# A change to a kernel

A Trainium2 kernel in raw Bass. Each change is traced through the code before it is run; then its result is given, and at the end why.

## The inputs

From the reference program:

~~~python
kernel_name = 'mk_early_fusion_d1_tok_img4096_r4_d1d05e'
~~~

The reference program's inputs, by name, type and shape:

~~~text
x: float32 [16, 128, 64, 2]
txt: float32 [16, 32, 1024]
L0_tok_log_dt: float32 [128]
L0_tok_B: float32 [128, 64, 2]
L0_tok_inv_A_real: float32 [128, 64]
L0_tok_A_imag: float32 [128, 64]
L0_attn_weight: float32 [1024, 1024]
L0_attn_mask: int32 [1024, 1024]
L0_ffn_gate: float32 [8, 16]
L0_ffn_kernel: float32 [1024, 1024]
L0_ffn_bias: float32 [1024]
L0_ffn_lora_A: float32 [16, 32, 1024]
L0_ffn_lora_B: float32 [16, 1024, 32]
L0_ffn_lora_A_shared: float32 [32, 1024]
L0_ffn_lora_B_shared: float32 [1024, 32]
~~~

## The kernel

This version passes the check below. Parts that the changes do not touch are left out, as marked.

~~~python
import math
from contextlib import ExitStack
import concourse.bass as bass
from concourse import mybir
def build_fusion_layer(
    nc: bass.Bass,
    x: bass.AP,
    txt: bass.AP,
    log_dt: bass.AP,
    B: bass.AP,
    inv_A_real: bass.AP,
    A_imag: bass.AP,
    attn_w: bass.AP,
    attn_mask: bass.AP,
    gate: bass.AP,
    ffn_w: bass.AP,
    bias: bass.AP,
    lora_A: bass.AP,
    lora_B: bass.AP,
    lora_A_shared: bass.AP,
    lora_B_shared: bass.AP,
    out: bass.AP,
):
    F32, F32R, I32 = mybir.dt.float32, mybir.dt.float32r, mybir.dt.int32
    ALU, ACT, AX = mybir.AluOpType, mybir.ActivationFunctionType, mybir.AxisListType
    P = 128
    CH, H, N, _ = x.shape
    _, TXT, D = txt.shape
    ROWS = H + TXT
    NB, NLORA = gate.shape
    RANK = lora_A.shape[1]
    KC = D // P
    HALF = D // 2
    GR = 32
    NT = CH * GR // P
    CPT = CH // NT
    HBLK = H // GR
    GROUPS = HBLK + 1
    STEP, NA = P, D // P
    NB0, NB1 = 8, 16
    HS = GR // NT
    NE = NB0 + NB1 + NA
    GP = P // RANK
    NG = NLORA // GP
    LR = 3 * RANK
    LK = LR + 1
    OPB = D // P
    EPS = 1e-5
    MAGIC = 1.5 * 2.0 ** 23
    TWO_PI = 6.283185
    PI_1, PI_2, PI_3 = 6.28125, 1.93500518798828125e-3, 3.0199157663e-7
    LN2_HI, LN2_LO = 0.693359375, -2.12194440e-4
    taps = nc.dram_tensor("taps", [H, CH, D], F32, kind="Internal").ap()
    mid = nc.dram_tensor("mid", [GROUPS, NT, P, D], F32, kind="Internal").ap()
    ctx = ExitStack()
    with ctx:
        def sem(name):
            return ctx.enter_context(nc.semaphore(name))
        KB = 1024
        base = 16512
        at = {"end": base}
        def place(name, shape, dt, offset):
            size = 4
            for n in shape[1:]:
                size *= n
            at["end"] = offset + size
            return nc.alloc_sbuf_tensor_at(name, shape, dt, offset=offset)
        def after(name, shape, dt):
            return place(name, shape, dt, (at["end"] + 31) // 32 * 32)
        W0 = base
        w1_hi = place("w1_hi", [P, KC, D], F32R, W0)
        w1_lo = after("w1_lo", [P, KC, D], F32R)
        b_hi = place("b_hi", [LK, NT, D], F32R, W0)
        b_lo = after("b_lo", [LK, NT, D], F32R)
        S0 = W0 + 64 * KB
        c_re = place("c_re", [P, H, CH], F32, S0)
        c_im = after("c_im", [P, H, CH], F32)
        modes = after("modes", [P, 6, H], F32)
        turn = after("turn", [P, GR, NE], F32)
        mag = after("mag", [P, GR, NE], F32)
        decay = after("decay", [P, GR, NE], F32)
        SN = 2 * NB0 + 2 * NB1 + 3 * NA
        wave = after("wave", [P, GR, SN], F32)
        fdec = after("fdec", [P, 2, GR, NA], F32)
        lead = after("lead", [P, 2, GR, NA], F32)
        lead2 = after("lead2", [P, 2, GR, NA], F32)
        right = [after(f"right{i}", [P, HS, STEP], F32) for i in range(2)]
        left = [after(f"left{i}", [P, HS, CH, NA], F32) for i in range(2)]
        ST = at["end"]
        rtmp = after("rtmp", [P, HS, STEP], F32)
        ltmp = after("ltmp", [P, HS, CH, NA], F32)
        SK = at["end"]
        kst = [after(f"kst{i}", [P, HS, STEP], F32) for i in range(2)]
        assert at["end"] <= S0 + 80 * KB, at["end"] - S0
        x_nat = place("x_nat", [P, CH, N, 2], F32, ST)
        x_dup = place("x_dup", [P, 2, CH, 2, N], F32, S0 + 31 * KB)
        modes_in = place("modes_in", [P, 6, 2, N], F32, S0 + 55 * KB)
        XW = N + 1
        par = place("par", [P, 24, XW], F32, SK)
        pint = after("pint", [P, XW], I32)
        b_nat = after("b_nat", [P, N, 2], F32)
        a_nat = place("a_nat", [P, NG, D], F32, S0)
        bl_by_o = place("bl_by_o", [P, NG, OPB, GP, RANK], F32, S0)
        bl_nat = after("bl_nat", [P, NLORA, OPB, RANK], F32)
        b_tr = after("b_tr", [P, NG, D], F32)
        g_mat = after("g_mat", [P, NG, NB * RANK], F32)
        as_nat = after("as_nat", [RANK, D], F32)
        bs_nat = after("bs_nat", [P, OPB, RANK], F32)
        g_sel = after("g_sel", [NLORA, NG, P], F32)
        g_col = after("g_col", [P, NG, NB], F32)
        gate_t = after("gate_t", [NLORA, NB], F32)
        assert at["end"] <= S0 + 64 * KB
        w2_hi = place("w2_hi", [P, KC, D], F32R, S0)
        w2_lo = after("w2_lo", [P, KC, D], F32R)
        w2_raw = place("w2_raw", [P, KC, D], F32, S0 + 32 * KB)
        b_full = place("b_full", [LK, NT, D], F32, S0 + 64 * KB)
        A0 = S0 + 80 * KB
        w_nat = [place(f"w_nat{i}", [P, D], F32, at_) for i, at_ in
                 enumerate((A0, A0 + 4 * KB, A0 + 8 * KB, S0 + 47 * KB))]
        m_nat = [place(f"m_nat{i}", [P, D], I32, at_) for i, at_ in
                 enumerate((A0 + 12 * KB, A0 + 16 * KB, A0 + 20 * KB, S0 + 51 * KB))]
        a_hi = place("a_hi", [P, KC, NT, LR], F32R, A0)
        a_lo = after("a_lo", [P, KC, NT, LR], F32R)
        h_t = [place("h_t0", [P, D], F32, A0 + 24 * KB)] + [after(f"h_t{i}", [P, D], F32) for i in (1, 2, 3)]
        d_t = after("d_t", [P, D], F32)
        d_hl = [after(f"d_hl{i}", [P, KC, 2, P], F32R) for i in range(2)]
        d_hi, d_lo = ([d[:, :, z, :] for d in d_hl] for z in range(2))
        ident = after("ident", [P, P], F32)
        blocks = after("blocks", [P, P], F32)
        msum = [after(f"msum{i}", [P, D // 32], F32) for i in range(2)]
        etab = after("etab", [P, 2, NE], F32)
        half_pi = after("half_pi", [P, 2], F32)
        stat = after("stat", [P, 2, 6], F32)
        mv = after("mv", [P, 2], F32)
        sc = after("sc", [P, 8], F32)
        assert at["end"] <= 229368, at["end"]
        etab_i = place("etab_i", [P, 2, NE], I32, SK + 7 * KB + 512)
        rank_id = place("rank_id", [P, RANK], F32, S0 + 63 * KB)
        own_rows = place("own_rows", [LR, P], F32, W0 + 32 * KB)
        ax_f = after("ax_f", [LR, P], F32)
        ax_g = after("ax_g", [LR, P], F32)
        ax_hi = [after(f"ax_hi{i}", [LK, P], F32R) for i in range(2)]
        ax_lo = [after(f"ax_lo{i}", [LK, P], F32R) for i in range(2)]
        def banks(name, n):
            return ctx.enter_context(nc.psum_tensor(name, [P, n * HALF], F32))
        acc = [banks(f"acc{i}", 2) for i in range(2)]
        tp = [banks(f"tp{i}", 1) for i in range(2)]
        side = [banks(f"side{i}", 1) for i in range(2)]
        dup_ok = sem("dup_ok")
        bl_ok = sem("bl_ok")
        const_ok = sem("const_ok")
        par_in = sem("par_in")
        x_in = sem("x_in")
        w_in = [sem(f"w_in{i}") for i in range(4)]
        h_in = [sem(f"h_in{i}") for i in range(4)]
        h_out = [sem(f"h_out{i}") for i in range(4)]
        own = sem("own")
# ... lines 158 to 161 left out
        turn1_ok, sin1_ok = sem("turn1_ok"), sem("sin1_ok")
        modes_ok, msum_ok = sem("modes_ok"), sem("msum_ok")
        bs_ok, mask_ok = sem("bs_ok"), sem("mask_ok")
        acc_free = sem("acc_free")
        tp_full = sem("tp_full")
        hi_ok = sem("hi_ok")
        lo_ok = sem("lo_ok")
        var_ok, sd_ok = sem("var_ok"), sem("sd_ok")
        d_ok = sem("d_ok")
        gemm_ok = sem("gemm_ok")
        tab_ok, wave_ok = sem("tab_ok"), sem("wave_ok")
        lead_ok, ltmp_ok = sem("lead_ok"), sem("ltmp_ok")
        rmul_ok, lmul_ok = sem("rmul_ok"), sem("lmul_ok")
        r_ok, l_ok = sem("r_ok"), sem("l_ok")
        k_ok, k_ev = sem("k_ok"), sem("k_ev")
        k_out = [sem(f"k_out{i}") for i in range(4)]
        gate_in = sem("gate_in")
        la_in, lb_in = sem("la_in"), sem("lb_in")
        sel_ok, col_ok, g_ok = sem("sel_ok"), sem("col_ok"), sem("g_ok")
        a_ps, a_hi_ok, a_lo_ok = sem("a_ps"), sem("a_hi_ok"), sem("a_lo_ok")
        bt_ps, bt_ev = sem("bt_ps"), sem("bt_ev")
        bm_ps, bm_ev = sem("bm_ps"), sem("bm_ev")
        w2_in, w2_hi_ok, w2_lo_ok = sem("w2_in"), sem("w2_hi_ok"), sem("w2_lo_ok")
        rows_ok = sem("rows_ok")
        b_hi_ok, b_lo_ok = sem("b_hi_ok"), sem("b_lo_ok")
        ax_ps, ax_f_ok, ax_hi_ok, ax_lo_ok = sem("ax_ps"), sem("ax_f_ok"), sem("ax_hi_ok"), sem("ax_lo_ok")
        WU = KC
        UNITS = ["w0", "w1", "t0", "w2", "w3", "t1", "w4", "w5", "w6", "w7"]
        def tile_unit(t):
            return UNITS.index(f"t{t}") if isinstance(t, int) and t < 2 else WU + t
        def weight_unit(i):
            return UNITS.index(f"w{i}")
        G1 = GROUPS * NT
        KU = 10
        def h_count(phase, m):
            if phase == 1:
                return 64 * m + 16
            return 64 * HBLK + 32 + 16 * m
        block = ctx.enter_context(nc.Block())
        @block.sync
        def _(sp):
            def load_w(i):
                sp.dma_start(m_nat[i % 4][:, :], attn_mask[i * P:(i + 1) * P, :]).then_inc(w_in[i % 4], 16)
                sp.dma_start(w_nat[i % 4][:, :], attn_w[i * P:(i + 1) * P, :]).then_inc(w_in[i % 4], 16)
            def load_text(s):
                sp.dma_start(h_t[s][:, :], txt[CPT * s:CPT * (s + 1), :, :].rearrange("c t d -> (c t) d"))\
                  .then_inc(h_in[s], 16)
            sp.dma_start(par[:, 0, 0:N], A_imag).then_inc(par_in, 16)
            sp.dma_start(par[:, 1, 0:N], inv_A_real).then_inc(par_in, 16)
            sp.dma_start(par[:, 1, N:XW], log_dt.rearrange("(h o) -> h o", o=1)).then_inc(par_in, 16)
            sp.dma_start(b_nat[:, :, :], B).then_inc(par_in, 16)
            load_w(0)
            load_w(1)
            load_text(0)
            load_w(2)
            load_w(3)
            sp.dma_start(x_nat[:, :, :, :], x.rearrange("c h n z -> h c n z")).then_inc(x_in, 16)
            load_text(1)
            for i in range(4, KC):
                sp.wait_ge(msum_ok, i - 3)
                sp.wait_ge(tp_full, 2 * weight_unit(i - 4) + 2)
                load_w(i)
            load_text(2)
            load_text(3)
            def store_taps(m, s):
                sp.wait_ge(k_ev, KU + 2 * (NT * m + s) + 2)
                sp.dma_start(taps[bass.ds(GR * m + HS * s, HS), :, :].rearrange("h c (a b) -> (c a) h b", b=STEP),
                             kst[s % 2][:, :, :]).then_inc(k_out[s], 16)
            def store_mid(m, s):
                sp.wait_ge(acc_free, NT * m + s + 1)
                sp.dma_start(mid[bass.ds(m, 1), s, :, :].rearrange("o p d -> (o p) d"), h_t[s][:, :])\
                  .then_inc(h_out[s], 16)
            def load_block(m, s):
                sp.wait_ge(h_out[s], 16 * (m + 1))
                for c in range(CPT):
                    sp.dma_start(h_t[s][c * GR:(c + 1) * GR, :],
                                 taps[bass.ds(GR * m, GR), CPT * s + c, :]).then_inc(h_in[s], 16)
            def load_mid(g, slot, s):
                sp.dma_start(h_t[s][:, :], mid[bass.ds(slot, 1), s, :, :].rearrange("o p d -> (o p) d"))\
                  .then_inc(h_in[s], 16)
            def block_io(m, lora):
                first = isinstance(m, int) and m == 0
                if first:
                    store_mid(m, 0)
                store_taps(m, 0)
                if first:
                    store_mid(m, 1)
                if not first:
# ... lines 250 to 275 left out
            block_io(HBLK - 1, True)
            last = HBLK
            store_mid(last, 0)
            store_mid(last, 1)
            sp.wait_ge(h_out[0], 16 * GROUPS)
            load_mid(0, 1, 0)
            sp.wait_ge(bm_ev, 4)
            sp.dma_start(w2_raw[:, :, :], ffn_w.rearrange("(k p) n -> p k n", p=P)).then_inc(w2_in, 16)
            for s in range(2, NT):
                store_mid(last, s)
                sp.wait_ge(h_out[s - 1], 16 * GROUPS)
                load_mid(0, 1, s - 1)
            sp.wait_ge(h_out[NT - 1], 16 * GROUPS)
            load_mid(0, 1, NT - 1)
            def store_out(g, s):
                sp.wait_ge(acc_free, G1 + NT * g + s + 1)
                for c in range(CPT):
                    sp.dma_start(out[CPT * s + c, bass.ds(GR * g, GR), :], h_t[s][c * GR:(c + 1) * GR, :])\
                      .then_inc(h_out[s], 16)
            def next_in(g, slot, s):
                sp.wait_ge(h_out[s], 16 * GROUPS + 64 * (g + 1))
                load_mid(g + 1, slot, s)
            def group_io(g, slot):
                for s in range(NT):
                    store_out(g, s)
                    if s:
                        next_in(g, slot, s - 1)
                next_in(g, slot, NT - 1)
            with sp.Fori(0, HBLK - 1) as g:
                group_io(g, g + 2)
# ... lines 306 to 310 left out
        def exp_parts(e, then, fused, src, w, k, r, p, two_k):
            then(e.tensor_scalar(k, src, 1.0 / math.log(2.0), MAGIC, ALU.mult, ALU.add))
            then(e.tensor_scalar(k, k, MAGIC, None, ALU.subtract))
            fused(r, k, -LN2_HI, src, ALU.mult, ALU.add, w)
            fused(r, k, -LN2_LO, r, ALU.mult, ALU.add, w)
            then(e.tensor_scalar(p, r, 1.0 / math.factorial(7), None, ALU.mult))
            for n in range(6, 0, -1):
                fused(p, p, 1.0 / math.factorial(n), r, ALU.add, ALU.mult, w)
            then(e.tensor_scalar(two_k, k, 127.0, 2.0 ** 23, ALU.add, ALU.mult))
        def over_e(ap, n):
            return ap.unsqueeze(2).to_broadcast([P, GR, n])
        def over_h(ap, n):
            return ap.unsqueeze(1).to_broadcast([P, GR, n])
        def raw_turns(e, m):
            for j, e0, n in ((0, 0, NB0), (1, NB0, NB1), (2, NB0 + NB1, NA)):
                ins = e.tensor_tensor(turn[:, :, e0:e0 + n], over_e(modes[:, j, bass.ds(GR * m, GR)], n),
                                      over_h(etab[:, 0, e0:e0 + n], n), ALU.mult)
            return ins
        def exponents(e, m):
            return e.tensor_tensor(decay[:, :, :], over_e(modes[:, 3, bass.ds(GR * m, GR)], NE),
                                   over_h(etab[:, 1, :], NE), ALU.mult)
        @block.gpsimd
        def _(pool):
            n_own = [0]
            def then(ins):
                n_own[0] += 1
                ins.then_inc(own_pool, 1)
                pool.wait_ge(own_pool, n_own[0])
            nc.gpsimd.memset(blocks[:, :], 0.0).then_inc(own_pool, 1)
            nc.gpsimd.memset(half_pi[:, 0:1], math.pi / 2)
# ... lines 341 to 351 left out
            G = nc.gpsimd
            A = lambda j: par[:, j, 0:N]
            def fused(dst, a, scalar, b, op0, op1, w=N):
                then(G.tensor_scalar(par[:, 20, 0:w], a, scalar, None, op0))
                then(G.tensor_tensor(dst, par[:, 20, 0:w], b, op1))
            def wrap(dst, src, tmp):
                then(G.tensor_scalar(tmp, src, MAGIC, MAGIC, ALU.add, ALU.subtract))
                then(G.tensor_tensor(dst, src, tmp, ALU.subtract))
            pool.wait_ge(exp_ok, 1)
            dt = par[:, 8, N:XW]
            then(G.tensor_tensor(A(14), A(8), A(8), ALU.mult))
# ... lines 363 to 371 left out
            wrap(A(4), A(6), A(5))
            G.tensor_copy(modes_in[:, 0, 0, :], A(4)).then_inc(turn1_ok, 1)
            for j, mul in ((1, NB0), (2, STEP)):
                then(G.tensor_scalar(A(6), A(4), float(mul), None, ALU.mult))
                wrap(modes_in[:, j, 0, :], A(6), A(5))
            G.tensor_copy(modes_in[:, 3, 0, :], A(9))
            exp_parts(G, then, fused, A(9), N, A(5), A(6), A(7), pint[:, 0:N])
            tk = pint[:, 0:N].bitcast(F32)
            then(G.tensor_tensor(A(11), A(7), tk, ALU.mult))
            fused(A(11), tk, -1.0, A(11), ALU.add, ALU.add)
            pool.wait_ge(sin1_ok, 1)
            fused(A(12), A(3), -2.0, A(3), ALU.mult, ALU.mult)
            fused(A(12), A(11), 1.0, A(12), ALU.add, ALU.mult)
            then(G.tensor_tensor(A(12), A(12), A(11), ALU.add))
            fused(A(13), A(11), 1.0, A(2), ALU.add, ALU.mult)
            pool.wait_ge(recip_ok, 1)
            then(G.tensor_tensor(A(15), A(13), A(0), ALU.mult))
            then(G.tensor_tensor(A(16), A(12), A(8), ALU.mult))
# ... lines 390 to 397 left out
            then(G.tensor_tensor(A(18), b_im, A(16), ALU.mult))
            then(G.tensor_tensor(modes_in[:, 4, 0, :], A(17), A(18), ALU.subtract))
            then(G.tensor_tensor(A(17), b_re, A(16), ALU.mult))
            then(G.tensor_tensor(A(18), b_im, A(15), ALU.mult))
            then(G.tensor_tensor(modes_in[:, 5, 0, :], A(17), A(18), ALU.add))
            G.tensor_copy(modes_in[:, :, 1, :], modes_in[:, :, 0, :]).then_inc(modes_ok, 1)
            pool.wait_ge(k_ev, 4)
            pool.wait_ge(etab_ok, 1)
            raw_turns(G, 0).then_inc(turn0_ok, 1)
            exponents(G, 0)
            pool.wait_ge(whole0_ok, 1)
            G.tensor_tensor(turn[:, :, :], turn[:, :, :], mag[:, :, :], ALU.subtract).then_inc(turn0_ok, 1)
            def add_factors(m, s):
                q = NT * m + s
                if s == 0:
                    pool.wait_ge(lead_ok, m + 1)
                if not (isinstance(q, int) and q == 0):
                    pool.wait_ge(l_ok, q)
                G.tensor_tensor(ltmp[:, :, :, :],
                                c_im[:, bass.ds(GR * m + HS * s, HS), :].unsqueeze(3).to_broadcast([P, HS, CH, NA]),
                                lead[:, 1, HS * s:HS * (s + 1), :].unsqueeze(2).to_broadcast([P, HS, CH, NA]),
                                ALU.mult).then_inc(ltmp_ok, 1)
                pool.wait_ge(rmul_ok, q + 1)
                G.tensor_tensor(right[s % 2][:, :, :], right[s % 2][:, :, :], rtmp[:, :, :], ALU.add)\
                 .then_inc(r_ok, 1)
                if isinstance(m, int) and m == 0:
                    return
                pool.wait_ge(lmul_ok, q + 1)
                pool.wait_ge(ltmp_ok, q + 1)
                G.tensor_tensor(left[s % 2][:, :, :, :], left[s % 2][:, :, :, :], ltmp[:, :, :, :], ALU.add)\
                 .then_inc(l_ok, 1)
            for s in range(NT):
                add_factors(0, s)
            with pool.Fori(1, HBLK) as m:
                for s in range(NT):
                    add_factors(m, s)
            pool.wait_ge(gate_in, 16)
            then(nc.gpsimd.memset(g_sel[:, :, :], 0.0))
            nc.gpsimd.affine_select(out=g_sel[:, :, :].rearrange("n g (j r) -> n g j r", r=RANK),
                                    in_=g_sel[:, :, :].rearrange("n g (j r) -> n g j r", r=RANK),
                                    compare_op=ALU.not_equal, fill=1.0, base=0,
                                    pattern=[[-GP, NG], [-1, GP], [0, RANK]], channel_multiplier=1)\
              .then_inc(sel_ok, 1)
            pool.wait_ge(lb_in, 48)
            pool.wait_ge(a_ps, KC)
            for g in range(NG):
                nc.gpsimd.tensor_copy(bl_by_o[:, g, :, :, :],
                                      bl_nat[:, GP * g:GP * (g + 1), :, :].rearrange("p n c r -> p c n r"))\
                  .then_inc(bl_ok, 1)
            pool.wait_ge(gemm_ok, G1)
            then(nc.gpsimd.memset(own_rows[2 * RANK:LR, :], 1.0))
            then(nc.gpsimd.memset(own_rows[0:2 * RANK, :], 0.0))
            for i in range(2):
                then(nc.gpsimd.memset(ax_hi[i][LR:LK, :].bitcast(F32), 1.0))
                then(nc.gpsimd.memset(ax_lo[i][LR:LK, :].bitcast(F32), 0.0))
# ... lines 453 to 455 left out
        def _(act):
            def hi_unit(u, dst):
                for b in range(2):
                    act.wait_ge(tp_full, 2 * u + b + 1)
                    nc.scalar.activation(dst[:, 4 * b:4 * b + 4, :],
                                         tp[b][:, :].rearrange("p (k r) -> p k r", k=4), ACT.Copy)\
                      .then_inc(hi_ok, 1)
            def hi_tile(t, s):
                if not (isinstance(t, int) and t < 2):
                    act.wait_ge(gemm_ok, t - 1)
                hi_unit(tile_unit(t), d_hi[s % 2])
            def std(t):
                act.wait_ge(var_ok, t + 1)
                nc.scalar.activation(sc[:, 1:2], sc[:, 0:1], ACT.Sqrt).then_inc(sd_ok, 1)
            def waves(m):
                act.wait_ge(tab_ok, m + 1)
                if not (isinstance(m, int) and m == 0):
                    act.wait_ge(rmul_ok, NT * m)
                nc.scalar.activation(decay[:, :, :], decay[:, :, :], ACT.Exp)
                re, im = slice(0, N), slice(N, P)
                def put(part, w0, n, e0, form):
                    src = mag if form.endswith("cos") else turn
                    scale = {"cos": -TWO_PI, "-cos": TWO_PI, "sin": TWO_PI, "-sin": -TWO_PI}[form]
                    bias_ap = {"cos": half_pi[part, 0:1], "-cos": half_pi[part, 1:2]}.get(form, 0.0)
                    return nc.scalar.activation(wave[part, :, w0:w0 + n], src[part, :, e0:e0 + n], ACT.Sin,
                                                bias=bias_ap, scale=scale)
                put(re, 0, NB0, 0, "cos")
                put(im, 0, NB0, 0, "sin")
                put(re, NB0, NB0, 0, "sin")
                put(im, NB0, NB0, 0, "cos")
                w0, e0 = 2 * NB0, NB0
                put(slice(0, P), w0, NB1, e0, "cos")
                put(re, w0 + NB1, NB1, e0, "-sin")
                put(im, w0 + NB1, NB1, e0, "sin")
                w0, e0 = 2 * NB0 + 2 * NB1, NB0 + NB1
                put(re, w0, NA, e0, "cos")
                put(im, w0, NA, e0, "-sin")
                put(re, w0 + NA, NA, e0, "-sin")
                put(im, w0 + NA, NA, e0, "-cos")
                put(re, w0 + 2 * NA, NA, e0, "-cos")
                put(im, w0 + 2 * NA, NA, e0, "sin").then_inc(wave_ok, 1)
            def taps_out(m, s):
                if s >= 2:
                    act.wait_ge(k_out[s - 2], 16 * (m + 1))
                for b in range(2):
                    act.wait_ge(k_ok, KU + 2 * (NT * m + s) + b + 1)
                    nc.scalar.activation(kst[s % 2][:, 4 * b:4 * b + 4, :],
                                         side[b][:, :].rearrange("p (h b) -> p h b", b=STEP), ACT.Copy)\
                      .then_inc(k_ev, 1)
            def modes_out():
                for g in range(2):
                    act.wait_ge(k_ok, 2 + g + 1)
                    n = (4, 2)[g]
                    nc.scalar.activation(modes[:, 4 * g:4 * g + n, :],
                                         side[g][:, 0:n * P].rearrange("p (j h) -> p j h", j=n), ACT.Copy)\
                      .then_inc(k_ev, 1)
            def double(z, g):
                nc.scalar.copy(x_dup[:, z, 4 * g:4 * g + 4, :, :],
                               x_nat[:, 4 * g:4 * g + 4, :, z].unsqueeze(2).to_broadcast([P, 4, 2, N]))\
                  .then_inc(dup_ok, 1)
            def hi_weight(i):
                hi_unit(weight_unit(i), w1_hi[:, :, i * P:(i + 1) * P])
            def c_out(g):
                act.wait_ge(k_ok, (g if g < 2 else g + 2) + 1)
                dst = (c_re, c_im)[g // 4]
                nc.scalar.activation(dst[:, :, 4 * (g % 4):4 * (g % 4) + 4],
                                     side[g % 2][:, :].rearrange("p (c h) -> p h c", c=4), ACT.Copy)\
                  .then_inc(k_ev, 1)
            hi_weight(0)
            std(0)
            hi_weight(1)
            hi_tile(0, 0)
            hi_weight(2)
            hi_weight(3)
            act.wait_ge(turn1_ok, 1)
            nc.scalar.activation(par[:, 2, 0:N], par[:, 4, 0:N], ACT.Sin, scale=TWO_PI)
            nc.scalar.activation(par[:, 3, 0:N], par[:, 4, 0:N], ACT.Sin, scale=TWO_PI / 2).then_inc(sin1_ok, 1)
            act.wait_ge(x_in, 16)
            for g in range(4):
                double(0, g)
            std(1)
            hi_tile(1, 1)
            for g in range(4):
                double(1, g)
            for i in range(KC // 2, KC):
                if i == KC // 2 + 1:
                    modes_out()
                if i == KC - 1:
                    std(2)
                c_out(2 * i - KC)
                c_out(2 * i - KC + 1)
                hi_weight(i)
            waves(0)
            std(3)
            hi_tile(2, 2)
            taps_out(0, 0)
            hi_tile(3, 3)
            taps_out(0, 1)
            taps_out(0, 2)
            taps_out(0, 3)
            waves(1)
            std(4)
            hi_tile(4, 0)
            def part1(m, s, more):
                t = NT * m + s
                std(t + 1)
                for part in ((0,), (1, 2), (3,), ())[s]:
                    taps_out(m, part)
                hi_tile(t + 1, s + 1)
                if s == 1 and more:
                    waves(m + 1)
            with act.Fori(1, HBLK - 1) as m:
                for s in range(NT):
                    part1(m, s, True)
            for s in range(NT):
                part1(HBLK - 1, s, False)
# ... lines 572 to 616 left out
            def part2(g, s, more):
                t = G1 + NT * g + s
                act.wait_ge(ax_f_ok, t - G1 + 1)
                nc.scalar.activation(ax_hi[s % 2][0:LR, :], ax_f[:, :], ACT.Copy).then_inc(ax_hi_ok, 1)
                if more:
                    std(t + 1)
                    hi_tile(t + 1, s + 1)
# ... lines 624 to 629 left out
        def _(dve):
            V = nc.vector
            count = {"n": 0, "base": 0}
            def then(ins):
                count["n"] += 1
                ins.then_inc(own, 1)
                dve.wait_ge(own, count["base"] + count["n"])
            def repeat(begin, end, per_iteration, body):
                first, start = count["n"], count["base"]
                with dve.Fori(begin, end) as i:
                    count["base"] = i * per_iteration + (start - begin * per_iteration)
                    body(i)
                assert count["n"] - first == per_iteration, count["n"] - first
                count["base"], count["n"] = start, first + (end - begin) * per_iteration
            def fused(dst, a, scalar, b, op0, op1, w):
                then(V.scalar_tensor_tensor(dst, a, scalar, b, op0, op1))
            W = lambda j: par[:, j, :]
            dve.wait_ge(par_in, 64)
            exp_parts(V, then, fused, W(1), XW, W(5), W(6), W(7), pint[:, :])
            V.scalar_tensor_tensor(W(8), W(7), 1.0, pint[:, :].bitcast(F32), ALU.add, ALU.mult).then_inc(exp_ok, 1)
            dve.wait_ge(const_ok, 1)
            V.tensor_copy(etab[:, :, :], etab_i[:, :, :]).then_inc(etab_ok, 1)
            dve.wait_ge(etab_ok, 1)
            def mask_sums(i):
                dve.wait_ge(w_in[i % 4], 32 * (i // 4 + 1))
                V.tensor_reduce(msum[i % 2][:, :], m_nat[i % 4][:, :].rearrange("p (k j) -> p k j", j=32),
                                AX.X, ALU.add).then_inc(msum_ok, 1)
            def mask_weight(i):
                dve.wait_ge(bs_ok, i + 1)
                rows = w_nat[i % 4][:, :].rearrange("p (k j) -> p k j", j=32)
                V.scalar_tensor_tensor(rows, acc[i % 2][:, HALF:HALF + D // 32].unsqueeze(2)
                                       .to_broadcast([P, D // 32, 32]), 0.0, rows,
                                       ALU.is_gt, ALU.mult).then_inc(mask_ok, 1)
            def lo_unit(u, hi, lo):
                for b in range(2):
                    dve.wait_ge(hi_ok, 2 * u + b + 1)
                    V.tensor_tensor(lo[:, 4 * b:4 * b + 4, :], tp[b][:, :].rearrange("p (k r) -> p k r", k=4),
                                    hi[:, 4 * b:4 * b + 4, :].bitcast(F32), ALU.subtract).then_inc(lo_ok, 1)
            def lo_weight(i):
                cols = slice(i * P, (i + 1) * P)
                lo_unit(weight_unit(i), w1_hi[:, :, cols], w1_lo[:, :, cols])
            def lo_tile(t, s):
                lo_unit(tile_unit(t), d_hi[s % 2], d_lo[s % 2])
            def variance(t, slot, in_count):
                dve.wait_ge(h_in[slot], in_count)
                V.bn_stats(stat[:, 0, :], h_t[slot][:, 0:HALF])
                V.bn_stats(stat[:, 1, :], h_t[slot][:, HALF:D])
                dve.drain()
                then(V.bn_aggr(mv[:, :], stat[:, :, :].rearrange("p a b -> p (a b)")))
                V.tensor_scalar(sc[:, 0:1], mv[:, 1:2], EPS, None, ALU.add).then_inc(var_ok, 1)
            def scale(t, slot):
                dve.wait_ge(sd_ok, t + 1)
                then(V.reciprocal(sc[:, 2:3], sc[:, 1:2]))
                then(V.scalar_tensor_tensor(sc[:, 3:4], sc[:, 2:3], sc[:, 2:3], sc[:, 0:1], ALU.mult, ALU.mult))
                then(V.tensor_scalar(sc[:, 3:4], sc[:, 3:4], -0.5, 1.5, ALU.mult, ALU.add))
                then(V.tensor_tensor(sc[:, 4:5], sc[:, 2:3], sc[:, 3:4], ALU.mult))
                if not (isinstance(t, int) and t == 0):
                    dve.wait_ge(tp_full, 2 * tile_unit(t - 1) + 2)
                V.tensor_scalar(d_t[:, :], h_t[slot][:, :], mv[:, 0:1], sc[:, 4:5], ALU.subtract, ALU.mult)\
                 .then_inc(d_ok, 1)
            def normalise(t, slot, in_count):
                variance(t, slot, in_count)
                scale(t, slot)
            def add_rows(t, s):
                dve.wait_ge(gemm_ok, t + 1)
                V.tensor_tensor(h_t[s][:, :], acc[s % 2][:, :], h_t[s][:, :], ALU.add).then_inc(acc_free, 1)
            def nearest():
                return V.tensor_scalar(mag[:, :, :], turn[:, :, :], MAGIC, MAGIC, ALU.add, ALU.subtract)
            def magnitudes():
                V.tensor_scalar(mag[:, :, :].bitcast(I32), turn[:, :, :].bitcast(I32), 0x7FFFFFFF, None,
                                ALU.bitwise_and).then_inc(tab_ok, 1)
            def turns(m):
                then(raw_turns(V, m))
                then(nearest())
                then(V.tensor_tensor(turn[:, :, :], turn[:, :, :], mag[:, :, :], ALU.subtract))
                exponents(V, m)
                magnitudes()
            def tables(m):
                dve.wait_ge(wave_ok, m + 1)
                w0, e0 = 0, 0
                for n in (NB0, NB1):
                    pair = wave[:, :, w0:w0 + 2 * n].rearrange("p h (z n) -> p h z n", z=2)
                    V.tensor_tensor(pair, pair, decay[:, :, e0:e0 + n].unsqueeze(2).to_broadcast([P, GR, 2, n]),
                                    ALU.mult)
                    w0, e0 = w0 + 2 * n, e0 + n
                then(V.tensor_tensor(fdec[:, :, :, :],
                                     modes[:, 4:6, bass.ds(GR * m, GR)].unsqueeze(3).to_broadcast([P, 2, GR, NA]),
                                     decay[:, :, e0:e0 + NA].unsqueeze(1).to_broadcast([P, 2, GR, NA]), ALU.mult))
                if not (isinstance(m, int) and m == 0):
                    dve.wait_ge(l_ok, NT * m)
                for z, dst in ((0, lead), (1, lead2)):
                    ins = V.tensor_tensor(dst[:, :, :, :],
                                          wave[:, :, w0 + z * NA:w0 + (z + 2) * NA]
                                          .rearrange("p h (z n) -> p z h n", z=2),
                                          fdec[:, z, :, :].unsqueeze(1).to_broadcast([P, 2, GR, NA]), ALU.mult)
                then(ins)
                V.tensor_tensor(lead[:, :, :, :], lead[:, :, :, :], lead2[:, :, :, :], ALU.add).then_inc(lead_ok, 1)
                dve.wait_ge(lead_ok, m + 1)
            def factors(m, s):
                q = NT * m + s
                hs = slice(HS * s, HS * (s + 1))
                first = isinstance(m, int) and q == 0
                if not (isinstance(m, int) and q < 2):
                    dve.wait_ge(k_ok, KU + 2 * q - 2)
                w1 = 2 * NB0
                r4 = right[s % 2][:, :, :].rearrange("p h (b a) -> p h b a", a=NB0)
                t4 = rtmp[:, :, :].rearrange("p h (b a) -> p h b a", a=NB0)
                def outer(dst, w, x0):
                    return V.tensor_tensor(dst, wave[:, hs, w:w + NB1].unsqueeze(3).to_broadcast([P, HS, NB1, NB0]),
                                           wave[:, hs, x0:x0 + NB0].unsqueeze(2).to_broadcast([P, HS, NB1, NB0]),
                                           ALU.mult)
                outer(r4, w1, 0)
                if not first:
                    dve.wait_ge(r_ok, q)
                outer(t4, w1 + NB1, NB0).then_inc(rmul_ok, 1)
                V.tensor_tensor(left[s % 2][:, :, :, :],
                                c_re[:, bass.ds(GR * m + HS * s, HS), :].unsqueeze(3).to_broadcast([P, HS, CH, NA]),
                                lead[:, 0, hs, :].unsqueeze(2).to_broadcast([P, HS, CH, NA]), ALU.mult)\
                 .then_inc(lmul_ok, 1)
                if isinstance(m, int) and m == 0:
                    dve.wait_ge(lmul_ok, q + 1)
                    dve.wait_ge(ltmp_ok, q + 1)
                    V.tensor_tensor(left[s % 2][:, :, :, :], left[s % 2][:, :, :, :], ltmp[:, :, :, :], ALU.add)\
                     .then_inc(l_ok, 1)
            def text(t):
                normalise(t, t, h_count(1, 0))
            mask_sums(0)
            mask_weight(0)
            mask_sums(1)
            mask_weight(1)
            lo_weight(0)
            text(0)
            mask_sums(2)
            lo_weight(1)
            mask_sums(3)
            mask_weight(2)
            lo_tile(0, 0)
            mask_weight(3)
            lo_weight(2)
            dve.wait_ge(den_ok, 1)
            V.reciprocal(par[:, 14, 0:N], par[:, 14, 0:N]).then_inc(recip_ok, 1)
            lo_weight(3)
            mask_sums(4)
            mask_sums(5)
            text(1)
            lo_tile(1, 1)
            mask_weight(4)
            mask_sums(6)
            mask_weight(5)
            lo_weight(4)
            mask_sums(7)
            mask_weight(6)
            lo_weight(5)
            mask_weight(7)
            variance(2, 2, h_count(1, 0))
            dve.wait_ge(turn0_ok, 1)
            nearest().then_inc(whole0_ok, 1)
            scale(2, 2)
            lo_weight(6)
            dve.wait_ge(turn0_ok, 2)
            magnitudes()
            lo_weight(7)
            variance(3, 3, h_count(1, 0))
            add_rows(0, 0)
            tables(0)
            lo_tile(2, 2)
            scale(3, 3)
            factors(0, 0)
            factors(0, 1)
            add_rows(1, 1)
            lo_tile(3, 3)
            factors(0, 2)
            factors(0, 3)
            turns(1)
            add_rows(2, 2)
            normalise(4, 0, h_count(1, 1))
            lo_tile(4, 0)
            tables(1)
            factors(1, 0)
            factors(1, 1)
            add_rows(3, 3)
            def part1(m, s, more):
                t = NT * m + s
                normalise(t + 1, (s + 1) % NT, h_count(1, m + (s + 1) // NT))
                if s == 0 and more:
                    turns(m + 1)
                elif s == 1:
                    factors(m, 3)
                elif s == 2 and more:
                    tables(m + 1)
                lo_tile(t + 1, s + 1)
                if s == 0:
# ... lines 822 to 833 left out
            V.tensor_tensor(g_mat[:, :, :].rearrange("p g (b r) -> p (g b) r", r=RANK),
# ... lines 835 to 837 left out
             .then_inc(g_ok, 1)
            normalise(t0 + 1, 1, h_count(1, HBLK))
            lo_tile(t0 + 1, 1)
            add_rows(t0, 0)
            for k in range(KC):
# ... lines 843 to 846 left out
                V.tensor_tensor(a_lo[:, k, :, 2 * RANK:LR],
                                side[k % 2][:, NB * RANK:(NB + 1) * RANK].unsqueeze(1).to_broadcast([P, NT, RANK]),
                                a_hi[:, k, :, 2 * RANK:LR].bitcast(F32), ALU.subtract).then_inc(a_lo_ok, 1)
            normalise(t0 + 2, 2, h_count(1, HBLK))
            lo_tile(t0 + 2, 2)
            add_rows(t0 + 1, 1)
            normalise(t0 + 3, 3, h_count(1, HBLK))
            lo_tile(t0 + 3, 3)
            add_rows(t0 + 2, 2)
            normalise(G1, 0, h_count(2, 0))
            def w2_low(k):
                dve.wait_ge(w2_hi_ok, k + 1)
                V.tensor_tensor(w2_lo[:, k, :], w2_raw[:, k, :], w2_hi[:, k, :].bitcast(F32), ALU.subtract)\
                 .then_inc(w2_lo_ok, 1)
# ... lines 861 to 866 left out
            def split_up():
                for s in range(NT):
                    dve.wait_ge(b_hi_ok, s + 1)
                    V.tensor_tensor(b_lo[:, s, :], b_full[:, s, :], b_hi[:, s, :].bitcast(F32), ALU.subtract)\
                     .then_inc(b_lo_ok, 1)
            dve.wait_ge(rows_ok, 1)
            def part2(g, s, more):
# ... lines 874 to 881 left out
                if more:
                    normalise(t + 1, (s + 1) % NT, h_count(2, g + (s + 1) // NT))
                    lo_tile(t + 1, s + 1)
                if isinstance(t, int) and t == G1:
# ... lines 886 to 894 left out
        def _(pe):
            mm = nc.tensor.matmul
            pe.wait_ge(const_ok, 1)
            def c_transposes(g):
                pe.wait_ge(dup_ok, g + 1)
                fill = g if g < 2 else g + 2
                if fill >= 2:
                    pe.wait_ge(k_ev, fill - 1)
                for j in range(4):
                    c, z = 4 * (g % 4) + j, g // 4
                    ins = nc.tensor.transpose(side[g % 2][:, j * P:(j + 1) * P],
                                              x_dup[:, z, c, :, :].rearrange("h t n -> h (t n)"), ident[:, :])
                ins.then_inc(k_ok, 1)
            def mode_transposes():
                pe.wait_ge(k_ev, 2)
                pe.wait_ge(modes_ok, 1)
                for g, n in ((0, 4), (1, 2)):
                    for j in range(n):
                        ins = nc.tensor.transpose(side[g][:, j * P:(j + 1) * P],
                                                  modes_in[:, 4 * g + j, :, :].rearrange("h z n -> h (z n)"), ident[:, :])
                    ins.then_inc(k_ok, 1)
            def block_sums(i):
                pe.wait_ge(msum_ok, i + 1)
                if i >= 2:
                    pe.wait_ge(mask_ok, i - 1)
                mm(acc[i % 2][:, HALF:HALF + D // 32], blocks[:, :], msum[i % 2][:, :], start=True, stop=True)\
                  .then_inc(bs_ok, 1)
            def transposes(u, src, first=False):
                for b in range(2):
                    if not first:
                        pe.wait_ge(lo_ok, 2 * u - 1 + b)
                    for j in range(4):
                        k = 4 * b + j
                        ins = nc.tensor.transpose(tp[b][:, j * P:(j + 1) * P], src[:, k * P:(k + 1) * P], ident[:, :])
                    ins.then_inc(tp_full, 1)
            def weight_tile(i):
                pe.wait_ge(mask_ok, i + 1)
                transposes(weight_unit(i), w_nat[i % 4], i == 0)
            def split_mm(dst, l_hi, l_lo, r_hi, r_lo, start, stop):
                mm(dst, l_hi, r_hi, start=start, stop=False)
                mm(dst, l_hi, r_lo, start=False, stop=False)
                return mm(dst, l_lo, r_hi, start=False, stop=stop)
            def tile_transposes(t):
                pe.wait_ge(d_ok, t + 1)
                transposes(tile_unit(t), d_t)
            def product(s, chunks, r_hi, r_lo, end, halves=(0, 1)):
                for k in chunks:
                    for half in halves:
                        cols = slice(half * HALF, (half + 1) * HALF)
                        ins = split_mm(acc[s % 2][:, cols], d_hi[s % 2][:, k, :], d_lo[s % 2][:, k, :],
                                       r_hi[:, k, cols], r_lo[:, k, cols], k == 0, end and k == KC - 1)
                return ins
            def begin(t):
                pe.wait_ge(lo_ok, 2 * tile_unit(t) + 2)
                if not (isinstance(t, int) and t < 2):
                    pe.wait_ge(acc_free, t - 1)
            FIRST, SECOND = range(0, KC // 2), range(KC // 2, KC)
            def tile1(t, s, taps=None, early_taps=None, split=KC // 2):
                begin(t)
                if early_taps is not None:
                    tap_products(*early_taps)
                product(s, range(0, split), w1_hi, w1_lo, True)
                if taps is not None:
                    tap_products(*taps)
                tile_transposes(t + 1)
                product(s, range(split, KC), w1_hi, w1_lo, True).then_inc(gemm_ok, 1)
            def tap_products(m, s):
                q = NT * m + s
                pe.wait_ge(r_ok, q + 1)
                pe.wait_ge(l_ok, q + 1)
                pe.wait_ge(k_ev, KU + 2 * q)
                for h in range(HS):
                    ins = mm(side[h // 4][:, (h % 4) * STEP:(h % 4 + 1) * STEP],
                             left[s % 2][:, h, :, :].rearrange("p c a -> p (c a)"), right[s % 2][:, h, :],
                             start=True, stop=True)
                    if h % 4 == 3:
                        ins.then_inc(k_ok, 1)
# ... lines 972 to 979 left out
            weight_tile(3)
            pe.wait_ge(lo_ok, 2 * weight_unit(3) + 2)
            product(0, FIRST, w1_hi, w1_lo, True, (0,))
            block_sums(4)
# ... lines 984 to 1017 left out
            def block1(m):
                for s in range(NT):
                    tile1(NT * m + s, s, {0: (m, 0), 1: (m, 2)}.get(s), {1: (m, 1), 2: (m, 3)}.get(s),
                          KC // 2 + (1 if s == 3 else 0))
# ... lines 1022 to 1024 left out
            pe.wait_ge(sel_ok, 1)
            pe.wait_ge(k_ev, KU + 2 * t0)
            for g in range(NG):
                ins = mm(side[0][:, g * NB:(g + 1) * NB], g_sel[:, g, :], gate_t[:, :], start=True, stop=True)
# ... lines 1029 to 1078 left out
            def down(t, s):
                for k in range(KC):
                    both = d_hl[s % 2][:, k, :, :].rearrange("p z r -> p (z r)")
                    mm(side[s % 2][0:LR, 0:2 * P], a_hi[:, k, s, :], both, start=(k == 0), stop=False)
                    ins = mm(side[s % 2][0:LR, 0:2 * P], a_lo[:, k, s, :], both, start=False, stop=(k == KC - 1))
                ins.then_inc(ax_ps, 1)
            def up(t, s):
                pe.wait_ge(ax_lo_ok, t - G1 + 1)
                for half in range(2):
                    cols = slice(half * HALF, (half + 1) * HALF)
                    ins = split_mm(acc[s % 2][:, cols], ax_hi[s % 2][:, :], ax_lo[s % 2][:, :],
                                   b_hi[:, s, cols], b_lo[:, s, cols], False, True)
                return ins
# ... lines 1092 to 1115 left out
_INS = ['x', 'txt', 'L0_tok_log_dt', 'L0_tok_B', 'L0_tok_inv_A_real', 'L0_tok_A_imag', 'L0_attn_weight',
        'L0_attn_mask', 'L0_ffn_gate', 'L0_ffn_kernel', 'L0_ffn_bias', 'L0_ffn_lora_A', 'L0_ffn_lora_B',
        'L0_ffn_lora_A_shared', 'L0_ffn_lora_B_shared']
_OUTS = [((16, 160, 1024), 'float32')]
def kernel(**inputs):
# ... lines 1121 to 1126 left out
    for name in _INS:
        a = _np.ascontiguousarray(inputs[name])
        arrays[f"in_{name}_dram"] = a
        args.append(nc.dram_tensor(f"in_{name}_dram", a.shape, _mybir.dt.from_np(a.dtype), kind="ExternalInput").ap())
    for i, (shape, dtype) in enumerate(_OUTS):
        dt = _mybir.dt.from_np(_np.dtype(dtype))
        args.append(nc.dram_tensor(f"out_{i}_dram", shape, dt, kind="ExternalOutput").ap())
# ... lines 1134 to 1138 left out
~~~

## The check

Each version is built for the chip and then run in the instruction-level simulator with its race detector on. The run must end, and the outputs must be finite and agree with the reference within bounds. A version can fail by a data race, a semaphore race, a deadlock, NaN or inf, wrong values, a read of memory that it has not written, or a refusal by the build. The simulator fills memory that was never written with NaN and refuses most reads of bytes that still belong to an earlier tile. The race detector takes semaphore waits and drains, with what follows from them, as order. Queue order serves between TensorE's matmuls and transposes, except in the row-tile case below; on another engine it does not order a compute instruction's write after an earlier compute instruction's read, whatever the distance. It also counts as data races, when nothing orders them, two engines on one PSUM bank and 32-partition quadrant, reads included; two matmuls from different row tiles of one tiling mode into one bank and quadrant; and two Pool instructions in which different Q7 cores both read or both write the same 16 partitions, the cores being counted from each operand's start partition. A wait on an engine's compute instruction covers its earlier compute instructions. Most reads of SBUF or PSUM bytes last written under another tensor's name are refused, padding included.

## Change 1, to the kernel above

~~~diff
--- before.py
+++ after.py
@@ -93,8 +93,8 @@
         kst = [after(f"kst{i}", [P, HS, STEP], F32) for i in range(2)]
         assert at["end"] <= S0 + 80 * KB, at["end"] - S0
         x_nat = place("x_nat", [P, CH, N, 2], F32, ST)
-        x_dup = place("x_dup", [P, 2, CH, 2, N], F32, S0 + 31 * KB)
-        modes_in = place("modes_in", [P, 6, 2, N], F32, S0 + 55 * KB)
+        x_dup = place("x_dup", [P, 2, CH, 2, N], F32, S0 + 46 * KB)
+        modes_in = place("modes_in", [P, 6, 2, N], F32, S0 + 31 * KB)
         XW = N + 1
         par = place("par", [P, 24, XW], F32, SK)
         pint = after("pint", [P, XW], I32)
@@ -115,15 +115,15 @@
         w2_raw = place("w2_raw", [P, KC, D], F32, S0 + 32 * KB)
         b_full = place("b_full", [LK, NT, D], F32, S0 + 64 * KB)
         A0 = S0 + 80 * KB
-        w_nat = [place(f"w_nat{i}", [P, D], F32, at_) for i, at_ in
-                 enumerate((A0, A0 + 4 * KB, A0 + 8 * KB, S0 + 47 * KB))]
-        m_nat = [place(f"m_nat{i}", [P, D], I32, at_) for i, at_ in
-                 enumerate((A0 + 12 * KB, A0 + 16 * KB, A0 + 20 * KB, S0 + 51 * KB))]
+        w_nat = [place(f"w_nat{i}", [P, D], F32, A0 + i * 4 * KB) for i in range(3)]
+        m_nat = [place(f"m_nat{i}", [P, D], I32, A0 + (12 + i * 4) * KB) for i in range(3)]
         a_hi = place("a_hi", [P, KC, NT, LR], F32R, A0)
         a_lo = after("a_lo", [P, KC, NT, LR], F32R)
         h_t = [place("h_t0", [P, D], F32, A0 + 24 * KB)] + [after(f"h_t{i}", [P, D], F32) for i in (1, 2, 3)]
         d_t = after("d_t", [P, D], F32)
         d_hl = [after(f"d_hl{i}", [P, KC, 2, P], F32R) for i in range(2)]
+        w_nat.append(place("w_nat3", [P, D], F32, at["end"] - 8 * KB))
+        m_nat.append(after("m_nat3", [P, D], I32))
         d_hi, d_lo = ([d[:, :, z, :] for d in d_hl] for z in range(2))
         ident = after("ident", [P, P], F32)
         blocks = after("blocks", [P, P], F32)
@@ -189,6 +189,7 @@
         UNITS = ["w0", "w1", "t0", "w2", "w3", "t1", "w4", "w5", "w6", "w7"]
         def tile_unit(t):
             return UNITS.index(f"t{t}") if isinstance(t, int) and t < 2 else WU + t
+        W_SLOT = [0, 1, 2, 3, 0, 1, 2, 0]
         def weight_unit(i):
             return UNITS.index(f"w{i}")
         G1 = GROUPS * NT
@@ -201,8 +202,13 @@
         @block.sync
         def _(sp):
             def load_w(i):
-                sp.dma_start(m_nat[i % 4][:, :], attn_mask[i * P:(i + 1) * P, :]).then_inc(w_in[i % 4], 16)
-                sp.dma_start(w_nat[i % 4][:, :], attn_w[i * P:(i + 1) * P, :]).then_inc(w_in[i % 4], 16)
+                slot = W_SLOT[i]
+                if slot in W_SLOT[:i]:
+                    last = max(j for j in range(i) if W_SLOT[j] == slot)
+                    sp.wait_ge(msum_ok, last + 1)
+                    sp.wait_ge(tp_full, 2 * weight_unit(last) + 2)
+                sp.dma_start(m_nat[slot][:, :], attn_mask[i * P:(i + 1) * P, :]).then_inc(w_in[slot], 16)
+                sp.dma_start(w_nat[slot][:, :], attn_w[i * P:(i + 1) * P, :]).then_inc(w_in[slot], 16)
             def load_text(s):
                 sp.dma_start(h_t[s][:, :], txt[CPT * s:CPT * (s + 1), :, :].rearrange("c t d -> (c t) d"))\
                   .then_inc(h_in[s], 16)
@@ -217,12 +223,11 @@
             load_w(3)
             sp.dma_start(x_nat[:, :, :, :], x.rearrange("c h n z -> h c n z")).then_inc(x_in, 16)
             load_text(1)
-            for i in range(4, KC):
-                sp.wait_ge(msum_ok, i - 3)
-                sp.wait_ge(tp_full, 2 * weight_unit(i - 4) + 2)
+            for i in range(4, KC - 1):
                 load_w(i)
             load_text(2)
             load_text(3)
+            load_w(KC - 1)
             def store_taps(m, s):
                 sp.wait_ge(k_ev, KU + 2 * (NT * m + s) + 2)
                 sp.dma_start(taps[bass.ds(GR * m + HS * s, HS), :, :].rearrange("h c (a b) -> (c a) h b", b=STEP),
@@ -426,6 +431,7 @@
                 pool.wait_ge(ltmp_ok, q + 1)
                 G.tensor_tensor(left[s % 2][:, :, :, :], left[s % 2][:, :, :, :], ltmp[:, :, :, :], ALU.add)\
                  .then_inc(l_ok, 1)
+            pool.wait_ge(k_ev, KU)
             for s in range(NT):
                 add_factors(0, s)
             with pool.Fori(1, HBLK) as m:
@@ -540,12 +546,13 @@
             for i in range(KC // 2, KC):
                 if i == KC // 2 + 1:
                     modes_out()
-                if i == KC - 1:
+                if i == KC - 2:
                     std(2)
                 c_out(2 * i - KC)
                 c_out(2 * i - KC + 1)
                 hi_weight(i)
-            waves(0)
+                if i == KC - 2:
+                    waves(0)
             std(3)
             hi_tile(2, 2)
             taps_out(0, 0)
@@ -651,12 +658,12 @@
             V.tensor_copy(etab[:, :, :], etab_i[:, :, :]).then_inc(etab_ok, 1)
             dve.wait_ge(etab_ok, 1)
             def mask_sums(i):
-                dve.wait_ge(w_in[i % 4], 32 * (i // 4 + 1))
-                V.tensor_reduce(msum[i % 2][:, :], m_nat[i % 4][:, :].rearrange("p (k j) -> p k j", j=32),
+                dve.wait_ge(w_in[W_SLOT[i]], 32 * W_SLOT[:i + 1].count(W_SLOT[i]))
+                V.tensor_reduce(msum[i % 2][:, :], m_nat[W_SLOT[i]][:, :].rearrange("p (k j) -> p k j", j=32),
                                 AX.X, ALU.add).then_inc(msum_ok, 1)
             def mask_weight(i):
                 dve.wait_ge(bs_ok, i + 1)
-                rows = w_nat[i % 4][:, :].rearrange("p (k j) -> p k j", j=32)
+                rows = w_nat[W_SLOT[i]][:, :].rearrange("p (k j) -> p k j", j=32)
                 V.scalar_tensor_tensor(rows, acc[i % 2][:, HALF:HALF + D // 32].unsqueeze(2)
                                        .to_broadcast([P, D // 32, 32]), 0.0, rows,
                                        ALU.is_gt, ALU.mult).then_inc(mask_ok, 1)
@@ -779,21 +786,22 @@
             lo_weight(4)
             mask_sums(7)
             mask_weight(6)
-            lo_weight(5)
-            mask_weight(7)
-            variance(2, 2, h_count(1, 0))
             dve.wait_ge(turn0_ok, 1)
             nearest().then_inc(whole0_ok, 1)
-            scale(2, 2)
-            lo_weight(6)
+            lo_weight(5)
+            variance(2, 2, h_count(1, 0))
             dve.wait_ge(turn0_ok, 2)
             magnitudes()
+            scale(2, 2)
+            mask_weight(7)
+            lo_weight(6)
+            tables(0)
             lo_weight(7)
             variance(3, 3, h_count(1, 0))
             add_rows(0, 0)
-            tables(0)
             lo_tile(2, 2)
             scale(3, 3)
+            dve.wait_ge(k_ev, KU)
             factors(0, 0)
             factors(0, 1)
             add_rows(1, 1)
@@ -929,7 +937,7 @@
                     ins.then_inc(tp_full, 1)
             def weight_tile(i):
                 pe.wait_ge(mask_ok, i + 1)
-                transposes(weight_unit(i), w_nat[i % 4], i == 0)
+                transposes(weight_unit(i), w_nat[W_SLOT[i]], i == 0)
             def split_mm(dst, l_hi, l_lo, r_hi, r_lo, start, stop):
                 mm(dst, l_hi, r_hi, start=start, stop=False)
                 mm(dst, l_hi, r_lo, start=False, stop=False)
~~~

### Trace

1. Hunks in diff order.
 - x_dup moves to S0+46K and modes_in to S0+31K.
 - w_nat and m_nat slots 0 to 2 keep their places; slot 3 moves into the last 8 KiB before at["end"], after d_hl.
 - W_SLOT = [0,1,2,3,0,1,2,0] is new.
 - load_w takes its own waits on msum_ok and tp_full.
 - load_w(7) is issued after the text loads.
 - Pool gains `pool.wait_ge(k_ev, KU)`.
 - ACT: std(2) moves to i=6, and waves(0) follows hi_weight(6).
 - DVE: mask_sums and mask_weight use W_SLOT; nearest, magnitudes, mask_weight(7) and tables(0) move; a k_ev wait precedes factors(0,0).
 - PE: weight_tile uses W_SLOT.

2. Shapes: out has 160 rows and txt gives 32, so H=128, HBLK=4, NT=4, HS=8, KC=8, NA=8, NE=32, N=64. Offsets from S0 in KiB:
 - c_re 0-8, c_im 8-16, modes 16-19, turn 19-23, mag 23-27, decay 27-31.
 - wave has SN=16+32+24=72, so 9 KiB: 31-40.
 - fdec 40-42, lead 42-44, lead2 44-46, right 46-54, left 54-62.
 - rtmp 62-66, ltmp 66-70, kst 70-78.
 - x_nat is 8 KiB at 62-70. x_dup is 16 KiB, now 46-62, exactly right and left. modes_in is 3 KiB, now 31-34, inside wave.
 The inputs x_dup, modes_in and x_nat do not overlap one another.

3. Does slot 3 damage d_hl? Each d_hl is 8*2*128*4 = 8 KiB, so w_nat3 is the first half of d_hl1 and m_nat3 the second. at["end"] returns to its old value, so ident and the rest do not move and the SBUF total is unchanged. The first writer of d_hl1 is hi_tile(1,1), after tp_full >= 2*5+1 = 11. PE issues the w3 transposes (unit 4) before t1 (unit 5), and the Trainium skill says matmuls complete in program order. w3's transposes waited for mask_ok 4, so mask_weight(3) and the earlier mask_sums(3) are complete. Both halves are dead by then. hi_tile(0,0) uses d_hl0 only. Closed by the tp_full wait.

4. Slot reuse in load_w:
 - i=4: last=0, msum_ok 1, tp_full 2.
 - i=5: last=1, msum_ok 2, tp_full 4.
 - i=6: last=2, unit 3, msum_ok 3, tp_full 8.
 - i=7: last=4, unit 6, msum_ok 5, tp_full 14.
 Each wait covers the mask read and the weight transposes. The reader counts are 32*count: i=4 gives 64 on w_in[0], i=7 gives 96, i=5 and i=6 give 64, i=3 gives 32. Each new pair of DMAs starts only after DVE passed the former full count, so no later increment can satisfy an earlier wait.

5. Can load_w(7) deadlock with mask_sums(7)? It needs the w4 transposes: mask_ok 5 and lo_ok 11 and 12. mask_weight(4) and lo_tile(1,1) supply those before. lo_weight(4), ahead of mask_sums(7) on DVE, needs the same transposes anyway. Text loads in front of it have no wait. It closes.

6. wave over modes_in: waves(0) runs at i=6, modes_out at i=5. modes_out waits k_ok 3 and 4, raised by PE's mode_transposes, which waited for modes_ok from Pool's final copy. So all Pool accesses and PE reads of modes_in precede ACT's first wave write. tab_ok 1 covers Pool's decay through turn0_ok 2. The puts fill all 72 columns on both partition halves, under the name wave, before tables reads them.

7. right and left over x_dup, rtmp and ltmp over x_nat: k_ev reaches 10 from eight c_outs and two modes_outs, all on ACT. The last c_out waited for PE's last x_dup reads, and every double precedes on ACT. DVE waits k_ev 10 before factors(0,0); Pool waits it before writing ltmp. The same waits cover c_re and c_im; lead_ok no longer implies c_im, since waves(0) now precedes c_out(6) and c_out(7).

8. Does DVE's early turn0_ok wait hang? It now precedes lo_weight(5). Pool needs k_ev 4, so modes_out, so mode_transposes. Part of the PE order is left out. Yet ACT runs modes_out before hi_weight(5) in both versions, and lo_weight(5) waits on hi_weight(5). So nothing requiring lo_ok 15 can stand ahead of mode_transposes on PE. mask_weight(7) was likewise behind lo_weight(5) before. PE may need up to lo_ok 14, mask_ok 7 and msum_ok 8, all issued already. The wait is met.

9. Continue the chain.
 - nearest raises whole0_ok; Pool raises turn0_ok to 2.
 - ACT does c_out(2), c_out(3), hi_weight(5); DVE does lo_weight(5) and variance(2), whose h_t2 load has no blocker.
 - ACT std(2) at i=6 gets var_ok 3.
 - magnitudes raises tab_ok, and scale(2,2) has sd_ok 3 and tp_full 12.
 - c_out(4), c_out(5), hi_weight(6) need lo_ok 16 and mask_ok 7, both present.
 - mask_weight(7) needs bs_ok 8. block_sums(7) needs msum_ok 8 and mask_ok 6; any c_transposes ahead of it need at most k_ev 8, which c_out(5) gives before waves.
 - waves(0) then needs tab_ok, already raised; tables(0) gets wave_ok.
 - c_out(6), c_out(7) and hi_weight(7) follow, with lo_weight(6) and mask_weight(7) issued before tables. lo_weight(7) follows.
 No cycle appears.

10. Could the later mask_weight(7) meet PE on acc[1]'s second bank? It still precedes lo_weight(6). Any PE wait of lo_ok 17 or mask_ok 8 covers it as before. d_ok 3 lost that implication, but tile_transposes(2) also waits lo_ok 19, which covers it. The product lines of tile 1 are left out; for their second half they need w1 columns of weights 4 to 7, whose last part comes after mask_weight(7).

11. Statistics: variance(3) stays after scale(2,2), with `dve.drain()` before bn_aggr overwrites mv and chained waits before sc[0]. ACT's sc[1] write waits var_ok 4. mag is rewritten by magnitudes only after turn0_ok 2, when Pool's read is complete. tables(0) adds the same number of `then` waits, so the own count stays consistent.

12. Legality: no operand gains a new engine or memory kind. m_nat3 is I32, w_nat3 F32, at 32-byte aligned places.

13. Weighing: the riskiest new access is the right and left write over x_dup, closed by the two k_ev 10 waits, with slot 3 inside d_hl1 next, closed by tp_full 11. What remains open is the omitted PE order, bounded by step 8. The forecast is a pass.

Verdict before the run: it passes the check (chance of passing: 88 in 100).

### Result

The version passed the check.

## Why change 1 passed

A near version failed with a data race:

~~~text
RaceCondition: Single-core race (core 0)
WRITE(lead_61) without proper synchronization with prior op READ(x_dup_72) which is PE instruction #159, but this WRITE is only synchronized with PE instructions through #158.
Prior Instruction I-3092 :  PE Matmult wait:S[k_ev]>=7 out=[dt.float32@side0_set:[[512, 128], [1, 128]]] in=[dt.float32@ident_108_set:[[128, 128], [1, 128]], dt.float32@x_dup_72_set+3072:[[4096, 128], [1, 128]]] start_tensor_calc=True stop_tensor_calc=True is_transpose=True tile_size=(128, 128) tile_position=(0, 0) 
[cut]
~~~

From that version to this one (the hunks that bear on the fault; 5 others are left out):

~~~diff
--- before.py
+++ after.py
@@ -94,6 +94,6 @@
         assert at["end"] <= S0 + 80 * KB, at["end"] - S0
         x_nat = place("x_nat", [P, CH, N, 2], F32, ST)
-        x_dup = place("x_dup", [P, 2, CH, 2, N], F32, S0 + 31 * KB)
-        modes_in = place("modes_in", [P, 6, 2, N], F32, S0 + 55 * KB)
+        x_dup = place("x_dup", [P, 2, CH, 2, N], F32, S0 + 46 * KB)
+        modes_in = place("modes_in", [P, 6, 2, N], F32, S0 + 31 * KB)
         XW = N + 1
         par = place("par", [P, 24, XW], F32, SK)
@@ -116,8 +116,6 @@
         b_full = place("b_full", [LK, NT, D], F32, S0 + 64 * KB)
         A0 = S0 + 80 * KB
-        w_nat = [place(f"w_nat{i}", [P, D], F32, at_) for i, at_ in
-                 enumerate((A0, A0 + 4 * KB, A0 + 8 * KB, S0 + 47 * KB))]
-        m_nat = [place(f"m_nat{i}", [P, D], I32, at_) for i, at_ in
-                 enumerate((A0 + 12 * KB, A0 + 16 * KB, A0 + 20 * KB, S0 + 51 * KB))]
+        w_nat = [place(f"w_nat{i}", [P, D], F32, A0 + i * 4 * KB) for i in range(3)]
+        m_nat = [place(f"m_nat{i}", [P, D], I32, A0 + (12 + i * 4) * KB) for i in range(3)]
         a_hi = place("a_hi", [P, KC, NT, LR], F32R, A0)
         a_lo = after("a_lo", [P, KC, NT, LR], F32R)
@@ -125,4 +123,6 @@
         d_t = after("d_t", [P, D], F32)
         d_hl = [after(f"d_hl{i}", [P, KC, 2, P], F32R) for i in range(2)]
+        w_nat.append(place("w_nat3", [P, D], F32, at["end"] - 8 * KB))
+        m_nat.append(after("m_nat3", [P, D], I32))
         d_hi, d_lo = ([d[:, :, z, :] for d in d_hl] for z in range(2))
         ident = after("ident", [P, P], F32)
@@ -427,4 +432,5 @@
                 G.tensor_tensor(left[s % 2][:, :, :, :], left[s % 2][:, :, :, :], ltmp[:, :, :, :], ALU.add)\
                  .then_inc(l_ok, 1)
+            pool.wait_ge(k_ev, KU)
             for s in range(NT):
                 add_factors(0, s)
@@ -796,4 +802,5 @@
             lo_tile(2, 2)
             scale(3, 3)
+            dve.wait_ge(k_ev, KU)
             factors(0, 0)
             factors(0, 1)
~~~

The easiest place to break was early `tables(0)`. `waves(0)` now follows `hi_weight(6)`, so `wave_ok` no longer implies the last `c_out` calls, and `tables(0)` may write while PE still transposes `x_dup`. In the near version `x_dup` sat at S0+31 KiB, spanning 31 to 47 and lying over `wave`, `fdec`, `lead` and `lead2`. The message names `x_dup` element 3072: 12 KiB in, at S0+43, inside `lead` (42 to 44). It is z=1, c=8, the first transpose of `c_transposes(6)`, whose wait is `k_ev>=7`. Before `waves(0)`, `c_out(5)` orders ACT after `c_transposes(5)` and `hi_weight(6)` orders it after the w6 transposes, but nothing there waits for `c_transposes(6)`; this fits an order that stops at #158, though the PE lines that would identify #158 are left out.

The line that keeps it right is `x_dup = place(..., S0 + 46 * KB)`: 46 to 62 is exactly `right` and `left`. Their first writes follow `dve.wait_ge(k_ev, KU)`, and `pool.wait_ge(k_ev, KU)` guards Pool's. KU is 10, reached only by the last `c_out`, which waits for the last transposes. `modes_in` under `wave` is dead after `modes_out()`. The former slot 3 at 47 to 55 would have met the moved `x_dup`, so it went into `d_hl1`, free until `hi_tile(1,1)`. The rule is the check's: a write must be ordered after another engine's earlier read. The starting kernel ran `waves(0)` after all `c_out` calls, which protected `lead`.

On a chip. No chip run of this version is shown, and a pass in the simulator leaves that open.

The trace in hindsight. Step 7 decided it, with the layout of step 2: both place `x_dup` exactly on `right` and `left` and close that with the two `k_ev` waits at 10. The offsets of step 2 also show that `fdec`, `lead` and `lead2` overlay none of the inputs, though no step says so; such an overlay is the very clash of the near version. Steps 8, 9 and 10 leaned partly on PE order in left-out lines; the pass settles, for the simulator, that the early `turn0_ok` wait does not hang and that the later `mask_weight(7)` meets no unordered PE access.

To carry over. When a consumer is moved ahead of the last reads of a setup buffer, list in bytes every buffer it writes and check that none overlays that buffer; for those that still do, find the wait that covers its last reader.
